# A change to a kernel

A Trainium2 kernel in raw Bass. Each change is traced through the code before it is run; then its result is given, and at the end why.

## The inputs

From the reference program:

~~~python
kernel_name = 'mk_macaron_d4_jaxref_r8_a52e1c'
~~~

The reference program's inputs, by name, type and shape:

~~~text
L0_attn_x: float32 [8, 256, 128]
L0_attn_w_qkv: float32 [128, 384]
L0_attn_w_out: float32 [128, 128]
L0_ffn_wqkv: float32 [2, 128, 1536]
L0_ffn_q_scale: float32 [2, 64]
L0_ffn_k_scale: float32 [2, 64]
L0_ffn_wo: float32 [2, 512, 128]
L0_ffn_ln_g: float32 [2, 128]
L0_ffn_ln_b: float32 [2, 128]
L0_ffn_w1: float32 [2, 128, 682]
L0_ffn_b1: float32 [2, 682]
L0_ffn_w2: float32 [2, 341, 128]
L0_ffn_b2: float32 [2, 128]
L1_attn_w_qkv: float32 [128, 384]
L1_attn_b_qkv: float32 [384]
L1_attn_w_out: float32 [128, 128]
L1_attn_b_out: float32 [128]
L1_ffn_W_fc: float32 [512, 128]
L1_ffn_W_proj: float32 [128, 512]
L2_attn_random_phases: float32 [128]
L2_attn_W_mag: float32 [128, 128]
L2_attn_b_mag: float32 [128]
L2_attn_W_q: float32 [128, 128]
L2_attn_b_q: float32 [128]
L2_attn_ln_g: float32 [512]
L2_attn_ln_b: float32 [512]
L2_attn_W1: float32 [256, 512]
L2_attn_b1: float32 [256]
L2_attn_W2: float32 [128, 256]
L2_attn_b2: float32 [128]
L2_ffn_W: float32 [128, 128]
L2_ffn_b: float32 [128]
L2_ffn_V_r: float32 [128, 32]
L2_ffn_C: float32 [128, 32]
L3_attn_gamma: float32 [128]
L3_attn_w_qkva: float32 [384, 128]
L3_ffn_ln1_g: float32 [128]
L3_ffn_ln1_b: float32 [128]
L3_ffn_ln2_g: float32 [128]
L3_ffn_ln2_b: float32 [128]
L3_ffn_mha_wq: float32 [2, 128, 16, 8]
L3_ffn_mha_bq: float32 [2, 16, 8]
L3_ffn_mha_wk: float32 [2, 128, 16, 8]
L3_ffn_mha_bk: float32 [2, 16, 8]
L3_ffn_mha_wv: float32 [2, 128, 16, 8]
L3_ffn_mha_bv: float32 [2, 16, 8]
L3_ffn_mha_wo: float32 [2, 16, 8, 128]
L3_ffn_mha_bo: float32 [2, 128]
L3_ffn_mha_rw: float32 [128, 2]
L3_ffn_mha_rb: float32 [2]
L3_ffn_ffn_rw: float32 [128, 8]
L3_ffn_ffn_rb: float32 [8]
L3_ffn_fw1: float32 [8, 128, 256]
L3_ffn_fw2: float32 [8, 256, 128]
~~~

## The kernel

This version passes the check below. Parts that the changes do not touch are left out, as marked.

~~~python
from contextlib import ExitStack
import numpy as np
import concourse.bass as bass
from concourse import mybir
F32 = mybir.dt.float32
BF16 = mybir.dt.bfloat16
U32 = mybir.dt.uint32
ALU = mybir.AluOpType
ACT = mybir.ActivationFunctionType
AXX = mybir.AxisListType.X
P = 128
BATCH, SEQ = 8, 256
# ... lines 13 to 24 left out
HEADS, KD = 16, P // 16
M_EXPERTS, EXPERTS, TOP_K, FF = 2, 8, 2, 2 * P
RANK = 32
def packed(parts):
    at, out = 0, {}
    for name, columns in parts:
# ... lines 31 to 39 left out
COL = {n: i for i, n in enumerate(COLUMNS)}
# ... lines 41 to 48 left out
PARTS, STACKS = 3, 4
SLOTS = ((0, 2), (1, 1), (2, 0), (0, 1), (1, 0), (0, 0))
RUNS = ((0, 3 * KD, PARTS * KD), (3, 2 * KD, (PARTS + 1) * KD), (5, KD + PARTS, (PARTS + 2) * KD))
# ... lines 52 to 65 left out
        self.sem, self.base = sem, base
    def at(self, n):
        return self.base + n
class Chain:
    def __init__(self, eng, sem):
        self.eng, self.sem, self.n = eng, sem, 0
# ... lines 72 to 74 left out
    def wait_ge(self):
        self.eng.wait_ge(self.sem, self.n)
class Arena:
    def __init__(self, whole, columns):
        self.whole, self.columns, self.used = whole, columns, 0
    def take(self, columns, rows=P):
        at = self.used
        self.used += columns
        assert self.used <= self.columns, (self.used, self.columns)
        return self.whole[0:rows, at:at + columns]
    def take_bf16(self, columns, rows=P):
        return self.take((columns + 1) // 2, rows).bitcast(BF16)
# ... lines 87 to 92 left out
class Kern:
    def __init__(self, nc, ctx, ins, out):
# ... lines 95 to 101 left out
        self.ident_b = self.sbuf("ident_b", [P, P], BF16)
        self.masks_b = self.sbuf("masks_b", [P, MASKS_N], BF16)
        self.minus = self.sbuf("minus", [PARTS * HEADS, SEQ], BF16)
# ... lines 105 to 107 left out
        self.ps = ctx.enter_context(nc.psum_tensor("ps", [P, BANKS, BANK], F32))
        self.scratch = nc.dram_tensor("scratch", (STACKS, 2 * (PARTS + 2), P, SEQ), BF16, kind="Internal").ap()
# ... lines 110 to 135 left out
        at, n = CONST[name]
# ... lines 137 to 140 left out
        at, n = W[group][name]
        return self.wt[group][:, at:at + n]
    def mm(self, o, lhsT, rhs, start=True, stop=True):
        return self.nc.tensor.matmul(o, lhsT, rhs, start=start, stop=stop, skip_group_check=True)
# ... lines 145 to 149 left out
    def sig(self, name, per):
        return self.k.flag(name, per)
    def wait_ge(self, eng, flag, n):
        if n > 0:
            eng.wait_ge(flag.sem, flag.at(n))
# ... lines 155 to 175 left out
    def sig(self, name, per):
        return self.k.flag(f"{self.tag}_{name}", per)
# ... lines 178 to 188 left out
        k, S, sd = self.k, self.k.nc.scalar, self.sd[:, chunk(c)]
# ... lines 190 to 192 left out
        S.activation(sd, sd, ACT.Exp, scale=-0.5).then_inc(self.inverted.sem, 1)
# ... lines 194 to 203 left out
    def tensor(self, eng, src_ready=None):
# ... lines 205 to 218 left out
    def vector(self, eng, ch, each=None):
# ... lines 220 to 225 left out
def shift_scalar(S, src, dst, cs):
    return S.activation(dst[0:64, cs], src[0:64, cs], ACT.Copy)
# ... lines 228 to 265 left out
class L0Attend(Stage):
    GROUPS, BLOCKS, TILES, OUT_AWAY, LATE, PAIRED, LAST = 2 * BATCH, 8, 4, 5, 10, 13, 13
    glu = None
    def __init__(self, k, l):
# ... lines 270 to 288 left out
        self.mx, self.negm, self.total, self.rinv = ([a.take(8) for _ in range(2)] for _ in range(4))
# ... lines 290 to 293 left out
        self.rooted, self.rn_ready, self.mixed = (self.sig(n, k_) for n, k_ in (("rooted", C), ("rn_ready", C), ("mixed", 32 * BATCH)))
        self.clamped, self.logged = self.sig("clamped", C), self.sig("logged", C)
        self.widened, self.spread, self.normed = self.sig("widened", BATCH), self.sig("spread", BATCH), self.sig("normed", G)
        self.valued, self.v_copied = self.sig("valued", self.TILES * C), self.sig("v_copied", self.TILES * C)
        self.half_scored = self.sig("half_scored", G - self.PAIRED)
        self.scored, self.topped, self.weighed, self.o_copied = (self.sig(n, G) for n in ("scored", "topped", "weighed", "o_copied"))
        self.exped, self.inverted, self.scaled, self.turned, self.turn_copied = (
            self.sig(n, 2 * G) for n in ("exped", "inverted", "scaled", "turned", "turn_copied"))
# ... lines 302 to 331 left out
    def project(self, eng, G, second):
# ... lines 333 to 338 left out
        if n >= 14:
            self.read(eng, n - (2 if second else 0))
            self.wait_ge(eng, self.v_copied, z - 2 if second else z - 3)
        elif n in (9, 13):
            self.wait_ge(eng, self.v_copied, 1 if n == 9 else 4)
# ... lines 344 to 346 left out
    def value(self, eng, v):
        k = self.k
        c, at = v // self.TILES, v % self.TILES * P
        self.read(eng, (3, 3, 3, 3, 12)[v] if v < 5 else 2 * v + 5)
        self.wait_ge(eng, self.v_copied, v if v in (2, 3) else v - 1)
        k.mm(k.ps[:, self.value_bank(v), :], self.H[c % 2][:, at:at + P], k.wp(self.w, "qkv")[:, 2 * INNER:3 * INNER]).then_inc(self.valued.sem, 1)
    def norm_sums(self, eng, c):
# ... lines 354 to 357 left out
        for half in range(2):
            for m in range(4):
                o = k.mm(k.ps[32 * m:32 * m + 32, 7, :], k.K("headsum"), self.sq[2 * m + half], start=half == 0, stop=half == 1)
        o.then_inc(self.norm_summed.sem, 1)
    def score(self, eng, G):
        k, mm = self.k, self.k.mm
        b, g, at = G // 2, G % 2, G // 2 % PER * SEQ
# ... lines 365 to 370 left out
        for js in ((0, 1), (2, 3)) if self.late(G) else ((0, 1, 2, 3),):
# ... lines 372 to 381 left out
            for t in range(2):
                for half in range(2):
                    for w in range(2):
                        q0 = at + t * P + w * WINDOW
                        for j in js:
                            rows = slice(32 * j, 32 * j + 32)
                            kb = y[rows, 4 + 2 * g + half, at:at + SEQ]
                            o = mm(self.scores(G, j)[w * WINDOW:(w + 1) * WINDOW, t * P:(t + 1) * P], y[rows, 2 * g + half, q0:q0 + WINDOW],
                                   self.keys(kb, w) if t else kb[:, 0:P], start=False, stop=half == 1)
# ... lines 391 to 398 left out
        ps = self.k.ps
# ... lines 400 to 402 left out
    def keys(self, y, w):
        parts = y.rearrange("p (x s) -> p x s", s=WINDOW)
        return parts[:, 2:4] if w else parts[:, 2:0:-1]
# ... lines 406 to 416 left out
    def turn(self, eng, q):
        k, G, p = self.k, q // 2, q % 2
        self.wait_ge(eng, self.scaled, q + 1)
# ... lines 420 to 422 left out
        if bank != 6:
            self.read(eng, self.BLOCKS * NCHUNK)
            self.wait_ge(eng, self.v_copied, min(G + 4, self.TILES * NCHUNK))
# ... lines 426 to 435 left out
    def weigh(self, eng, G):
        k, mm = self.k, self.k.mm
# ... lines 438 to 442 left out
        for p in range(2):
            pt = self.probT[(2 * G + p) % 4]
            for x, (t, s0, n) in enumerate(((0, 0, P), (1, 0, WINDOW), (1, WINDOW, WINDOW))):
# ... lines 446 to 460 left out
        k, ps = self.k, self.k.ps
# ... lines 462 to 513 left out
    def center(self, eng, c):
        self.wait_ge(eng, self.exped, 2 * self.GROUPS if c else 2 * self.GROUPS - 2)
        self.read(eng, self.BLOCKS * NCHUNK)
        self.wait_ge(eng, self.v_copied, self.TILES * NCHUNK)
# ... lines 518 to 533 left out
    def exps(self, eng, G, p):
        k, S = self.k, self.k.nc.scalar
        b, g = G // 2, G % 2
        rn = self.rn[b // PER % 2]
        if p == 0:
            self.wait_ge(eng, self.topped, G + 1)
# ... lines 540 to 560 left out
    def weighed_copy(self, eng, G):
# ... lines 562 to 567 left out
        k.nc.scalar.activation(self.oT[b % 2][:, 2 * g:2 * g + 2, :], k.ps[:, 6, :].rearrange("p (j s) -> p j s", j=2), ACT.Copy).then_inc(self.o_copied.sem, 1)
    def scalar(self, eng, ch):
        k, ps, S = self.k, self.k.ps, self.k.nc.scalar
        for G in self.steps():
# ... lines 572 to 574 left out
            if c is not None:
                self.wait_ge(eng, self.norm_summed, c + 1)
                S.activation(self.sums, ps[:, 7, :], ACT.Copy).then_inc(self.norm_copied.sem, 1)
# ... lines 578 to 629 left out
    def value_copy(self, eng, v):
        b = v // 2
        self.wait_ge(eng, self.valued, v + 1)
        self.wait_ge(eng, self.v_copied, v)
        self.wait_ge(eng, self.weighed, 2 * (b - 2))
        self.k.nc.vector.tensor_copy(self.va[b % 3][:, 2 * (v % 2), :], self.k.ps[:, self.value_bank(v), :]).then_inc(self.v_copied.sem, 1)
    def first_value(self, eng, v):
        self.wait_ge(eng, self.valued, v + 1)
        self.k.nc.scalar.activation(self.va[v // 2][:, 2 * (v % 2), :], self.k.ps[:, self.value_bank(v), :], ACT.Copy).then_inc(self.v_copied.sem, 1)
    def make_table(self, x):
        k, V, half = self.k, self.k.nc.vector, x % 2
        name = "qk"[x // 2]
        tab, col = self.tabs[x], k.C(f"L0_{name}s{self.l}_{half}")
        V.tensor_scalar(tab[:, 0, :], k.K(f"cos_{name}"), col, None, ALU.mult)
        V.tensor_scalar(tab[:, 1, :], k.K(f"sin_{name}"), col, -1.0 if half else 1.0, ALU.mult, ALU.mult)
# ... lines 645 to 649 left out
        G, at = q // 2, q % 2 * 4
# ... lines 651 to 658 left out
    def top(self, eng, ch, G):
# ... lines 660 to 662 left out
        ch.did(V.tensor_reduce(self.mx[G % 2].rearrange("p (y x t) -> p y x t", y=2, x=2), self.all_scores(G), AXX, ALU.max))
        ch.wait_ge()
        V.scalar_tensor_tensor(self.negm[G % 2].rearrange("p (j t) -> p j t", t=2), self.mx[G % 2].rearrange("p (j t) -> p j t", t=2), -1.0, rq,
                               ALU.mult, ALU.mult).then_inc(self.topped.sem, 1)
# ... lines 667 to 685 left out
        k, ps, V, l = self.k, self.k.ps, self.k.nc.vector, self.l
# ... lines 687 to 751 left out
    def scale(self, eng, q):
# ... lines 753 to 756 left out
        self.k.nc.gpsimd.tensor_tensor(pr, pr, rinv, ALU.mult).then_inc(self.scaled.sem, 1)
# ... lines 758 to 763 left out
    def sync(self, eng):
        for b in range(BATCH):
            va = self.va[b % 3]
            self.wait_ge(eng, self.v_copied, 2 * b + 2)
# ... lines 768 to 788 left out
class L0Glu(Stage):
# ... lines 790 to 808 left out
    def tensor(self, eng, ch):
        k, ps, mm = self.k, self.k.ps, self.k.mm
# ... lines 811 to 821 left out
        for c in range(NCHUNK):
# ... lines 823 to 829 left out
            for j, (at, n) in enumerate(HID_BLOCKS):
                m = mm(ps[:, 4 + c % 2, :], w2[0:n, j * P:(j + 1) * P], self.hh[c % 2][0:n, j * CHUNK:(j + 1) * CHUNK], start=j == 0, stop=j == 2)
            m.then_inc(self.down.sem, 1)
    def scalar(self, eng, ch):
        k, ps, S = self.k, self.k.ps, self.k.nc.scalar
        self.shift_low(3)
        for c in range(NCHUNK):
            for j, (at, n) in enumerate(HID_BLOCKS):
# ... lines 838 to 857 left out
        k, ps, V = self.k, self.k.ps, self.k.nc.vector
# ... lines 859 to 889 left out
class L0Scan(Stage):
# ... lines 891 to 902 left out
    def tensor(self, eng, ch):
        k, ps, mm = self.k, self.k.ps, self.k.mm
# ... lines 905 to 908 left out
        for i, (wn, dn) in enumerate((("kT", "dft_k1"), ("kT", "dft_k2"), ("vT", "dft_v1"), ("vT", "dft_v2"), ("qT", "dft_v1"), ("qT", "dft_v2"))):
# ... lines 910 to 936 left out
    def scalar(self, eng, ch):
        k, ps, S = self.k, self.k.ps, self.k.nc.scalar
        self.norm.scalar(eng)
        self.wait_ge(eng, self.folded, 1)
        S.activation(self.fold[:, 0:BANK], ps[:, 0, :], ACT.Copy)
        S.activation(self.fold[:, BANK:2 * BANK], ps[:, 1, :], ACT.Copy).then_inc(self.fold_copied.sem, 1)
        for c in range(NCHUNK):
            self.wait_ge(eng, self.keys, c + 1)
            S.activation(self.k1[:, chunk(c)], ps[:, 0, :], ACT.Copy).then_inc(self.copied.sem, 1)
            S.activation(self.t2[:, chunk(c)], ps[:, 1, :], ACT.Copy).then_inc(self.copied.sem, 1)
    def vector(self, eng, ch):
        k, ps, V = self.k, self.k.ps, self.k.nc.vector
# ... lines 949 to 978 left out
class Spike(Stage):
    takes_norm, next = True, None
    def __init__(self, k):
# ... lines 982 to 987 left out
        self.fired = [a.take_bf16(CHUNK) for _ in range(2 * SPIKE_STEPS)]
# ... lines 989 to 992 left out
        k, ps, mm = self.k, self.k.ps, self.k.mm
# ... lines 994 to 1022 left out
    def norm_tensor(self, eng, c, i):
# ... lines 1024 to 1026 left out
        for x, at in enumerate(((1, 4), (2, 4), (3, 2))):
# ... lines 1028 to 1032 left out
        for x, at in enumerate(((2, 1), (3, 1), (3, 3))):
            if (c, i) == at:
                n.mean(eng, x)
    def count(self, eng, c):
# ... lines 1037 to 1039 left out
        for i in range(SPIKE_STEPS):
            self.wait_ge(eng, self.spiked, SPIKE_STEPS * c + i + 1)
            k.mm(k.ps[:, 6 + c % 2, :], k.ident_b[:], self.fired[SPIKE_STEPS * (c % 2) + i], start=i == 0, stop=i == SPIKE_STEPS - 1).then_inc(self.counted.sem, 1)
            if c >= 2:
                self.norm_tensor(eng, c, i)
    def scalar(self, eng, ch):
        k, ps, S = self.k, self.k.ps, self.k.nc.scalar
# ... lines 1047 to 1050 left out
        for c in range(NCHUNK):
# ... lines 1052 to 1061 left out
            S.activation(self.y[:, chunk(c)], ps[:, 4 + c % 2, :], ACT.Copy).then_inc(self.copied.sem, 1)
# ... lines 1063 to 1083 left out
                ch.did(V.tensor_tensor(mem, fired[i - 1], u, ALU.add))
                ch.wait_ge()
                V.tensor_scalar(fired[i], mem, -1.0, None, ALU.is_lt).then_inc(self.spiked.sem, 1)
                if i < SPIKE_STEPS - 1:
                    ch.did(V.scalar_tensor_tensor(u, mem, BETA, y, ALU.mult, ALU.subtract))
                if c == NCHUNK - 1 and self.next is not None:
                    if i == 1:
                        self.add(eng, c - 1)
                    else:
                        self.next.norm.finish(eng, ch, i - 2)
            if c and (c < NCHUNK - 1 or self.next is None):
                self.add(eng, c - 1)
        self.add(eng, NCHUNK - 1)
    def add(self, eng, c):
        k, X = self.k, self.k.X[:, chunk(c)]
# ... lines 1099 to 1105 stand in the diff
    def __init__(self, k, name, group, tag, members, causal):
        super().__init__(k, name)
        a = self.arena
        self.group, self.tag, self.members, self.units, self.causal = group, tag, members, BATCH * members, causal
        self.h = a.take(TOKENS)
        self.whole = [a.take(TOKENS) for _ in range(self.STACKS)]
        self.buffer2 = self.whole[2:4]
        self.stacks = [t.bitcast(BF16).rearrange("p (x g s) -> p x g s", x=2, g=self.PAIRS) for t in self.whole]
        self.q, self.kk = [t[:, 0] for t in self.stacks], [t[:, 1] for t in self.stacks]
        self.qk = [a.take(2 * SEQ).rearrange("p (x s) -> p x s", x=2) for _ in range(2)]
        self.rest = a.take(2 * SEQ).rearrange("p (x s) -> p x s", x=2)
        self.parts = a.take_bf16(2 * PARTS * SEQ).rearrange("p (a s) -> p a s", a=2 * PARTS)
# ... lines 1118 to 1126 stand in the diff
        self.ctx = a.take(2 * P)
        self.ctxT = [a.take(SEQ) for _ in range(2)]
        self.scale = float(1.0 / np.sqrt(np.float32(KD)))
        self.n1 = P if causal else SEQ
        U, H = self.units, HEADS
        self.cleared, self.opened = self.sig("cleared", 1), self.sig("opened", 1)
# ... lines 1133 to 1139 stand in the diff
            self.sig(n, U) for n in ("raw_copied", "turned", "scaled", "turned_again", "ctx_copied"))
        self.summed, self.added = self.sig("summed", BATCH), self.sig("added", BATCH)
        self.loads = 2 * len(RUNS)
# ... lines 1143 to 1151 stand in the diff
        return g if s % 2 and 0 <= g < self.PAIRS * self.units else None
    def quad_at(self, s):
# ... lines 1154 to 1159 stand in the diff
    def follow(self, stage):
        if stage.takes_norm:
            self.next, stage.ahead = stage, True
            stage.norm.centers, stage.norm.means = (0, 1, 5, 6), (2, 3, 4, 7)
    def score_bank(self, s):
        return (0, 1, 5)[s % 3]
    def shifted_bank(self, h):
        return 2 + h % 3
    def is_unit(self, u):
        return 0 <= u < self.units
    def ends_batch(self, u):
        return self.is_unit(u) and u % self.members == self.members - 1
    def wait_out(self, eng, u):
        self.wait_ge(eng, self.added, (u + 1) // self.members)
    def project(self, eng, u):
# ... lines 1175 to 1177 left out
        for y, name in enumerate(("wq", "wk")):
            o = k.mm(k.ps[:, 7, y * SEQ:(y + 1) * SEQ], k.wp(self.group, name)[:, ms], self.h[:, bs])
        o.then_inc(self.projected.sem, 1)
    def bias(self, eng, u):
        k = self.k
        self.wait_ge(eng, self.projected, u + 1)
        self.wait_ge(eng, self.low, u - 1)
        for y, name in enumerate("qk"):
            o = k.nc.scalar.activation(self.qk[u % 2][:, y, :], k.ps[:, 7, y * SEQ:(y + 1) * SEQ], ACT.Identity, bias=k.C(f"{name}{self.tag}_{u % self.members}"))
        o.then_inc(self.biased.sem, 1)
    def heads_tensor(self, eng):
        k_, ps, mm, T, U = self.k, self.k.ps, self.k.mm, self.k.nc.tensor, self.units
        for s, k, i in self.steps():
            if s == 1 - 2 * HEADS:
                self.route_tensor(eng)
# ... lines 1193 to 1226 stand in the diff
                o.then_inc(self.valued.sem, 1)
            if i == 9 and self.is_unit(u):
                self.wait_ge(eng, self.scaled, u + 1)
                self.wait_ge(eng, self.v_copied, min(k + 1, U))
# ... lines 1231 to 1238 stand in the diff
                rows = slice(64 * e, 64 * e + self.ROWS)
                if i == 0:
                    stacked = self.stacked[k % self.STACKS]
                    eng.wait_ge(stacked.sem, stacked.at(16 * self.loads * (k // self.STACKS + 1)))
                self.wait_ge(eng, self.topped, s - 2)
                for t in range(2):
                    keys = SEQ if t else self.n1
                    o = mm(ps[:, self.score_bank(s), t * self.n1:t * self.n1 + keys], q[rows, i // 2, t * P:(t + 1) * P], kk[rows, i // 2, 0:keys])
                o.then_inc(self.scored.sem, 1)
            g = self.pair_at(s)
# ... lines 1249 to 1257 stand in the diff
                        rows = slice(64 * e, 64 * e + self.ROWS + PARTS)
                        o = mm(ps[:, self.shifted_bank(2 * g + e), at:at + cnt], kk[rows, x, t * P:(t + 1) * P], q[rows, x, st:st + cnt])
                        if t:
                            o.then_inc(self.shifted.sem, 1)
            w = self.quad_at(s)
            if w is not None:
                u, x = w // self.QUADS, w % self.QUADS
                self.wait_ge(eng, *((self.selected, 2 * w + 2) if self.causal else (self.exped, 4 * w + 4)))
                if w == 0:
                    self.wait_ge(eng, self.opened, 1)
                if x == 0:
                    self.wait_ge(eng, self.v_copied, u + 1)
                    self.wait_ge(eng, self.raw_copied, u)
                c, j = x // 2, x % 2
                for t, (st, cnt, at) in enumerate(((0, SEQ, 0), (SEQ - self.n1, self.n1, SEQ))):
                    for f in range(4):
                        h = 4 * x + f
                        v = self.va[u % 3][:, t * HEADS + h, (KD + 1) * (1 - j):(KD + 1) * (3 - j)]
                        o = mm(ps[32 * f:32 * f + 2 * (KD + 1), 6, c * SEQ + st:c * SEQ + st + cnt], v,
                               self.pt[(2 * w + f // 2) % 4][:, f % 2, at:at + cnt], start=j == 0 and t == 0, stop=j == 1 and t == 1)
                o.then_inc(self.weighed.sem, 1)
            c = self.norm_at(s, self.NORM_CENTERS)
            if c is not None:
                n = self.next.norm
                self.wait_ge(eng, self.topped, HEADS * U)
                self.wait_ge(eng, self.added, PER * (c + 1))
                n.center(c)
            c = self.norm_at(s, self.NORM_MEANS)
            if c is not None:
                self.wait_ge(eng, self.exped, HEADS * U)
                self.next.norm.mean(eng, c)
    def heads_scalar(self, eng):
        k_, ps, S = self.k, self.k.ps, self.k.nc.scalar
        for s, k, i in self.steps():
            if s == 1 - 2 * HEADS:
                self.route_scalar(eng)
# ... lines 1294 to 1306 stand in the diff
                if k == 0:
# ... lines 1308 to 1314 stand in the diff
            g = self.pair_at(s)
            if g is not None:
                both = SEQ + self.n1
                self.wait_ge(eng, self.weighed, (g - 4) // 2 + 1)
                for e in range(2):
                    self.wait_ge(eng, self.shifted, 2 * g + e + 1)
                    S.activation(self.pt[g % 4][:, e, 0:both], ps[:, self.shifted_bank(2 * g + e), 0:both], ACT.Exp, scale=self.scale).then_inc(self.exped.sem, 1)
            w = self.quad_at(s)
            if w is not None and w % self.QUADS == self.QUADS - 1:
                u = w // self.QUADS
                self.wait_ge(eng, self.weighed, w + 1)
                self.wait_ge(eng, self.turned, u)
                S.activation(self.raw, ps[:, 6, :], ACT.Copy).then_inc(self.raw_copied.sem, 1)
            c = self.norm_at(s, self.NORM_SQUARES)
            if c is not None:
                self.wait_overlaid(eng)
                self.next.norm.square(eng, c)
            c = self.norm_at(s, self.NORM_INVERTS)
            if c is not None:
                self.wait_overlaid(eng)
                self.next.norm.invert(eng, c)
# ... lines 1336 to 1342 stand in the diff
                ch.did(V.reciprocal(self.rinv, rows[:, :, :, KD]))
                ch.wait_ge()
                self.wait_ge(eng, self.turned_again, u)
                V.tensor_tensor(self.ctx.rearrange("p (a j d) -> p a j d", j=2, d=KD), rows[:, :, :, 0:KD],
                                self.rinv.unsqueeze(3).to_broadcast([P, HEADS, 2, KD]), ALU.mult).then_inc(self.scaled.sem, 1)
# ... lines 1348 to 1354 stand in the diff
                    for t, (st, end) in enumerate(((0, P), (P, 3 * P))):
                        o = V.tensor_tensor_reduce(self.masked[:, s % 3, st:end], ps[:, self.score_bank(s), st:end], self.k.mask_q[:, st:end], 1.0, MASKED, ALU.add, ALU.max, mx[:, t])
# ... lines 1357 to 1364 stand in the diff
            if c is not None:
                self.wait_overlaid(eng)
                self.next.norm.finish(eng, ch, c)
    def wait_overlaid(self, eng):
        self.wait_ge(eng, self.valued, self.units)
        self.wait_ge(eng, self.shifted, HEADS * (self.units - 2))
    def heads_gpsimd(self, eng, ch):
        G, U = self.k.nc.gpsimd, self.units
        for s, k, i in self.steps():
            g = self.pair_at(s)
            if self.causal and g is not None:
# ... lines 1376 to 1387 stand in the diff
                ch.wait_ge()
                ch.did(G.tensor_copy(parts[:, :, 1, :], self.mx_rest))
                ch.wait_ge()
                G.tensor_tensor(parts[:, :, 2, :], self.mx_rest, parts[:, :, 1, :], ALU.subtract).then_inc(self.mx_split.sem, 1)
            u = k + 2
            if i == (2 if u == 2 else 0) and self.is_unit(u):
                qk = self.qk[u % 2]
                self.wait_ge(eng, self.biased, u + 1)
                if u:
                    out = self.parts_out[(u - 1) % self.STACKS]
                    eng.wait_ge(out.sem, out.at(16 * ((u - 1) // self.STACKS + 1)))
                ch.did(G.tensor_copy(self.part(0), qk))
                ch.wait_ge()
                self.wait_ge(eng, self.low, u)
                ch.did(G.tensor_tensor(self.rest, qk, self.part(0), ALU.subtract))
                ch.wait_ge()
                ch.did(G.tensor_copy(self.part(1), self.rest))
                ch.wait_ge()
                G.tensor_tensor(self.part(2), self.rest, self.part(1), ALU.subtract).then_inc(self.low.sem, 1)
    def part(self, a):
        return self.parts[:, a:2 * PARTS - a:2 * PARTS - 1 - 2 * a, :]
# ... lines 1409 to 1421 stand in the diff
                scratch, out, stacked = self.k.scratch[i], self.parts_out[i], self.stacked[i]
                self.wait_ge(eng, self.low, u + 1)
                if turn:
                    eng.wait_ge(stacked.sem, stacked.at(16 * self.loads * turn))
                eng.dma_start(scratch[0:2 * PARTS].rearrange("a p s -> p a s"), self.parts).then_inc(out.sem, 16)
                eng.wait_ge(out.sem, out.at(16 * (turn + 1)))
                if u == 2:
                    self.last_norm.wait_done(eng, 3)
                    self.wait_prepared(eng)
                if u == 0 and self.r == 0:
                    eng.wait_ge(self.k.minus_stored, 16 * self.STACKS)
                self.wait_ge(eng, self.shifted, HEADS * (u - 3))
                rows = scratch.rearrange("a (r e g) s -> e (a r) (g s)", g=self.PAIRS, e=2)
                to = self.stacks[i].rearrange("p x g s -> p x (g s)")
                for slot, n, apart in RUNS:
                    for e in range(2):
# ... lines 1438 to 1443 stand in the diff
        return slice(u // self.members * SEQ, (u // self.members + 1) * SEQ)
    def wait_prepared(self, eng):
        pass
    def route_tensor(self, eng):
        pass
    def route_scalar(self, eng):
        pass
    def clear_values(self, eng, ch):
        G = self.k.nc.gpsimd
        for v in self.va:
            ch.did(G.memset(v, 0.0))
        ch.wait_ge()
        for v in self.va:
            m = G.memset(v[:, :, 2 * KD + 1:2 * KD + 2], 1.0)
# ... lines 1458 to 1460 left out
class L1Attend(SmallHeads):
# ... lines 1462 to 1510 left out
    def values_scalar(self, u):
        return self.k.nc.scalar.activation(self.va[u % 3][:, :, KD + 1:2 * KD + 1], self.k.ps[:, 7, 0:2 * P].rearrange("p (n d) -> p n d", d=KD), ACT.Copy)
    def context_scalar(self, eng, u):
        self.wait_ge(eng, self.summed, u - 1)
        self.k.nc.scalar.activation(self.ctxT[u % 2], self.k.ps[:, 7, 0:SEQ], ACT.Identity, bias=self.k.C("vL1_0")).then_inc(self.ctx_copied.sem, 1)
# ... lines 1516 to 1520 left out
class L2Ffn(Stage):
# ... lines 1522 to 1531 left out
        k, ps, mm = self.k, self.k.ps, self.k.mm
# ... lines 1533 to 1547 left out
    def scalar(self, eng, ch):
        k, ps, S = self.k, self.k.ps, self.k.nc.scalar
# ... lines 1550 to 1553 left out
        S.activation(self.wf, ps[:, 7, 0:P], ACT.Copy).then_inc(self.fold_copied.sem, 1)
# ... lines 1555 to 1577 left out
class L2Attend(Stage):
    def __init__(self, k):
# ... lines 1580 to 1597 left out
        (self.projected, self.sigmoided, self.offset, self.weighted, self.accumulated, self.am_logged, self.am_ready, self.parted, self.scanned,
         self.carried, self.scaled, self.crossed, self.retrieved, self.averaged, self.summed, self.dev_logged, self.dev_ready, self.down, self.added) = (
            self.sig(x, N) for x in (
                "projected", "sigmoided", "offset", "weighted", "accumulated", "am_logged", "am_ready", "parted", "scanned",
                "carried", "scaled", "crossed", "retrieved", "averaged", "summed", "dev_logged", "dev_ready", "down", "added"))
# ... lines 1603 to 1605 left out
        k, ps, mm = self.k, self.k.ps, self.k.mm
# ... lines 1607 to 1651 left out
    def sines(self, eng, n, r, sin_out, cos_out):
        S = self.k.nc.scalar
# ... lines 1654 to 1657 left out
        S.activation(cos_out, cos_out, ACT.Sin, bias=self.quarter, scale=-1.0).then_inc(self.sined.sem, 1)
    def scalar(self, eng, ch):
        k, ps, S = self.k, self.k.ps, self.k.nc.scalar
# ... lines 1661 to 1716 left out
    def weights(self, eng, n):
# ... lines 1718 to 1721 left out
        self.wait_ge(eng, self.scaled, n)
# ... lines 1723 to 1727 left out
    def vector(self, eng, ch):
        k, ps, V = self.k, self.k.ps, self.k.nc.vector
# ... lines 1730 to 1751 left out
        for n in range(NCHUNK + 1):
# ... lines 1753 to 1760 left out
            if n < NCHUNK:
# ... lines 1762 to 1770 left out
                TT(self.mi, self.mi, self.am, ALU.mult).then_inc(self.scaled.sem, 1)
# ... lines 1772 to 1775 left out
                self.wait_ge(eng, self.scaled, n + 1)
# ... lines 1777 to 1792 left out
    def gpsimd(self, eng, ch):
        G = self.k.nc.gpsimd
        self.wait_ge(eng, self.sined, 1)
        for n in range(NCHUNK):
# ... lines 1797 to 1805 left out
            self.wait_ge(eng, self.scaled, n + 1)
# ... lines 1807 to 1810 left out
class L3Scan(Stage):
    BANKS = (0, 2, 4), (6, 1, 3)
    def __init__(self, k):
# ... lines 1814 to 1820 left out
        (self.squared, self.summed, self.clamped, self.logged, self.rooted, self.scaled, self.projected, self.gated, self.opened, self.held) = (
            self.sig(x, N) for x in ("squared", "summed", "clamped", "logged", "rooted", "scaled", "projected", "gated", "opened", "held"))
    def tensor(self, eng, ch):
        k, ps, mm = self.k, self.k.ps, self.k.mm
# ... lines 1825 to 1828 left out
        for c in range(NCHUNK):
            self.wait_ge(eng, self.scaled, c + 1)
# ... lines 1831 to 1836 left out
        k, ps, S = self.k, self.k.ps, self.k.nc.scalar
# ... lines 1838 to 1850 left out
    def vector(self, eng, ch):
        k, ps, V = self.k, self.k.ps, self.k.nc.vector
# ... lines 1853 to 1860 left out
        for c in range(NCHUNK):
            h = self.h[:, chunk(c)]
            self.wait_ge(eng, self.rooted, c + 1)
            V.tensor_tensor(h, h, self.sd[:, chunk(c)], ALU.mult).then_inc(self.scaled.sem, 1)
# ... lines 1865 to 1877 left out
class Router:
# ... lines 1879 to 1894 left out
    def vector(self, eng, ch):
        s, k, V, e, mx = self.s, self.s.k, self.s.k.nc.vector, self.e, self.small
# ... lines 1897 to 1908 left out
        ch.did(V.tensor_reduce(mx, v, AXX, ALU.max))
        ch.wait_ge()
        V.tensor_tensor(v, v, mx.unsqueeze(2).to_broadcast([P, BATCH, e]), ALU.subtract).then_inc(self.shifted.sem, 1)
        s.wait_ge(eng, self.exped, 1)
        ch.did(V.tensor_reduce(mx, v, AXX, ALU.add))
        ch.wait_ge()
        ch.did(V.reciprocal(mx, mx))
        ch.wait_ge()
        ch.did(V.tensor_tensor(v, v, mx.unsqueeze(2).to_broadcast([P, BATCH, e]), ALU.mult))
        ch.wait_ge()
class L3Attend(SmallHeads):
# ... lines 1920 to 2017 left out
    def values_scalar(self, u):
        return self.k.nc.scalar.activation(self.va[u % 3][:, :, KD + 1:2 * KD + 1], self.k.ps[:, 7, 0:2 * P].rearrange("p (n d) -> p n d", d=KD),
                                           ACT.Copy, scale=self.mp[:, u:u + 1])
    def context_scalar(self, eng, u):
        self.wait_ge(eng, self.summed, u // M_EXPERTS)
        self.k.nc.scalar.activation(self.ctxT[u % M_EXPERTS], self.k.ps[:, 7, 0:SEQ], ACT.Identity, bias=self.bvp[:, u:u + 1]).then_inc(self.ctx_copied.sem, 1)
# ... lines 2024 to 2057 left out
        k, ps, mm = self.k, self.k.ps, self.k.mm
# ... lines 2059 to 2081 left out
        k, ps, S = self.k, self.k.ps, self.k.nc.scalar
# ... lines 2083 to 2090 left out
        k, ps, V = self.k, self.k.ps, self.k.nc.vector
# ... lines 2092 to 2153 left out
        at = eng.value_load(self.row_no[0:1, i:i + 1], min_val=0, max_val=(EXPERTS - 1) * EXPERT_N)
# ... lines 2155 to 2172 left out
def program(nc, ins, out, stages=tuple(range(12))):
    with ExitStack() as ctx:
# ... lines 2175 to 2184 left out
        with nc.Block() as block:
            @block.sync
            def _(eng):
# ... lines 2188 to 2195 left out
                for i in range(STACKS):
                    eng.dma_start(k.scratch[i, 2 * PARTS, 0:PARTS * HEADS], k.minus[:]).then_inc(k.minus_stored, 16)
                for n, s in enumerate(plan):
# ... lines 2199 to 2208 left out
            def _(eng):
# ... lines 2210 to 2212 left out
                for n, s in enumerate(plan):
# ... lines 2214 to 2217 left out
            def _(eng):
# ... lines 2219 to 2221 left out
                for n, s in enumerate(plan):
# ... lines 2223 to 2226 left out
            def _(eng):
# ... lines 2228 to 2230 left out
                for n, s in enumerate(plan):
# ... lines 2232 to 2235 left out
            def _(eng):
# ... lines 2237 to 2240 left out
                nc.gpsimd.tensor_copy(k.ident_b[:], k.K("ident"))
                nc.gpsimd.tensor_copy(k.masks_b[:], k.masks_f[:]).then_inc(k.ready, 1)
                for n, s in enumerate(plan):
# ... lines 2244 to 2246 left out
def constants():
# ... lines 2248 to 2257 left out
        own, before = np.where(key > inside + 32 * x, MASKED, 0.0), np.where(key < inside + 32 * x, MASKED, 0.0)
# ... lines 2259 to 2262 left out
    half = np.arange(0, L0_DIM, 2, dtype=f4)
    inv_freq = (f4(1.0) / f4(10000.0) ** (half / f4(L0_DIM))).astype(f4)
# ... lines 2265 to 2267 left out
    base = (half + f4(0.4 * L0_DIM)) / f4(1.4 * L0_DIM)
# ... lines 2269 to 2298 left out
def layout(a):
# ... lines 2300 to 2304 left out
    for l in range(DEPTH):
# ... lines 2306 to 2309 left out
        for half in range(2):
            for j, (at, n) in enumerate(HID_BLOCKS):
                v = np.zeros(P, f)
                v[:n] = a["L0_ffn_b1"][l][half * HID + at:half * HID + at + n]
                col[f"L0_b1{l}_{3 * half + j}"] = v
# ... lines 2315 to 2324 left out
    def by_feature(w_):
        return w_.reshape(-1, HEADS // 2, 2, KD).transpose(0, 3, 2, 1).reshape(-1, P)
# ... lines 2327 to 2366 left out
    for n, parts in g.items():
        out[n] = np.concatenate(parts, 1)
# ... lines 2369 to 2379 left out
~~~

## The check

Each version is built for the chip and then run in the instruction-level simulator with its race detector on. The run must end, and the outputs must be finite and agree with the reference within bounds. A version can fail by a data race, a semaphore race, a deadlock, NaN or inf, wrong values, a read of memory that it has not written, or a refusal by the build. The simulator fills memory that was never written with NaN and refuses most reads of bytes that still belong to an earlier tile.

## Change 1, to the kernel above

~~~diff
--- before.py
+++ after.py
@@ -1099,7 +1099,7 @@
         self.wait_ge(eng, self.counted, SPIKE_STEPS * (c + 1))
         k.nc.vector.scalar_tensor_tensor(X, k.ps[:, 6 + c % 2, :], 0.5 / SPIKE_STEPS, X, ALU.mult, ALU.add).then_inc(self.added.sem, 1)
 class SmallHeads(Stage):
-    PAIRS, QUADS, LAG = HEADS // 2, HEADS // 4, 25
+    PAIRS, QUADS, LAG = HEADS // 2, HEADS // 4, 17
     STACKS, ROWS = STACKS, KD * len(SLOTS)
     NORM_CENTERS, NORM_SQUARES, NORM_MEANS, NORM_INVERTS, NORM_FINISHES = (4, 6, 12), (25, 29, 30), (29, 38, 41), (31, 42, 44), (40, 44, 45)
     next = None
@@ -1118,9 +1118,9 @@
         self.masked = a.take_bf16(3 * 3 * P).rearrange("p (e s) -> p e s", e=3)
         self.va = [a.take(2 * HEADS * 3 * (KD + 1)).rearrange("p (n d) -> p n d", n=2 * HEADS) for _ in range(3)]
         self.mx = [a.take(2 * HEADS).rearrange("p (t h) -> p t h", t=2) for _ in range(2)]
-        self.mx_rest = a.take(2 * HEADS).rearrange("p (x g) -> p x g", x=4)
-        self.mx_parts = [a.take_bf16(2 * PARTS * HEADS).rearrange("p (x a g) -> p x a g", x=4, a=PARTS) for _ in range(2)]
-        self.mx_rows = [a.take_bf16(SEQ, PARTS * HEADS) for _ in range(2)]
+        self.mx_rest = a.take(HEADS).rearrange("p (x g) -> p x g", x=4)
+        self.mx_parts = [a.take_bf16(PARTS * HEADS).rearrange("p (x a g) -> p x a g", x=4, a=PARTS) for _ in range(2)]
+        self.mx_rows = [a.take_bf16(SEQ, PARTS * HEADS // 2) for _ in range(2)]
         self.pt = [a.take(2 * BANK).rearrange("p (h c) -> p h c", h=2) for _ in range(4)]
         self.raw = a.take(BANK)
         self.rinv = a.take(2 * HEADS).rearrange("p (a j) -> p a j", j=2)
@@ -1133,7 +1133,7 @@
         self.projected, self.biased, self.low = (self.sig(n, U) for n in ("projected", "biased", "low"))
         self.valued, self.v_copied = self.sig("valued", U), self.sig("v_copied", U)
         self.scored, self.topped = self.sig("scored", H * U), self.sig("topped", H * U)
-        self.mx_split, self.mx_turned, self.mx_copied = (self.sig(n, U) for n in ("mx_split", "mx_turned", "mx_copied"))
+        self.mx_split, self.mx_turned, self.mx_copied = (self.sig(n, 2 * U) for n in ("mx_split", "mx_turned", "mx_copied"))
         self.shifted, self.exped, self.selected = self.sig("shifted", H * U), self.sig("exped", H * U), self.sig("selected", self.PAIRS * U)
         self.weighed = self.sig("weighed", self.QUADS * U)
         self.raw_copied, self.turned, self.scaled, self.turned_again, self.ctx_copied = (
@@ -1143,9 +1143,9 @@
         turns = [(U + self.STACKS - 1 - i) // self.STACKS for i in range(self.STACKS)]
         self.parts_out = [self.sig(f"parts_out{i}", 16 * n) for i, n in enumerate(turns)]
         self.stacked = [self.sig(f"stacked{i}", 16 * self.loads * n) for i, n in enumerate(turns)]
-        self.mx_stacked = [self.sig(f"mx_stacked{i}", 32 * n) for i, n in enumerate(turns)]
+        self.mx_stacked = [self.sig(f"mx_stacked{i}", 64 * n) for i, n in enumerate(turns)]
     def steps(self):
-        for s in range(-2 * HEADS, HEADS * (self.units + 2) + 14):
+        for s in range(-2 * HEADS, HEADS * (self.units + 1) + 15):
             yield s, s // HEADS, s % HEADS
     def pair_at(self, s):
         g = (s - self.LAG) // 2
@@ -1154,6 +1154,9 @@
         s -= self.LAG + (7 if self.causal else 5)
         w = s // 4
         return w if s % 4 == 0 and 0 <= w < self.QUADS * self.units else None
+    def half_at(self, s):
+        y, at = divmod(s - 3, HEADS // 2)
+        return y - 1 if at == 0 and 0 <= y - 1 < 2 * self.units else None
     def norm_at(self, s, steps):
         t = s - HEADS * self.units
         return steps.index(t) if self.next is not None and t in steps else None
@@ -1193,34 +1196,37 @@
             u = k + 2
             if i == (2 if u == 2 else 0) and self.is_unit(u) and u >= 2:
                 self.wait_ge(eng, self.v_copied, k)
-                self.wait_ge(eng, self.ctx_copied, k - 3)
-                self.wait_out(eng, k - 4)
+                self.wait_ge(eng, self.ctx_copied, k - 2)
+                self.wait_out(eng, k - 3)
+                self.wait_ge(eng, self.mx_copied, 2 * k - 1)
                 if u == 2:
                     self.wait_prepared(eng)
                 self.project(eng, u)
-            u = k - 1
-            if i == 3 and self.is_unit(u):
-                self.wait_ge(eng, self.mx_split, u + 1)
+            y = self.half_at(s)
+            if y is not None:
+                u = y // 2
+                self.wait_ge(eng, self.mx_split, y + 1)
                 self.wait_ge(eng, self.biased, min(k + 3, U))
-                self.wait_ge(eng, self.ctx_copied, k - 3)
-                self.wait_out(eng, k - 4)
+                self.wait_ge(eng, self.v_copied, min(k if y % 2 else k + 1, U))
+                self.wait_ge(eng, self.ctx_copied, k - 2 if y % 2 else k - 1)
+                self.wait_out(eng, k - 3)
                 for t in range(2):
-                    o = mm(ps[0:PARTS * HEADS, 7, t * P:(t + 1) * P], self.mx_parts[u % 2][:, 2 * t:2 * t + 2].rearrange("p e a g -> p (e a g)"), k_.ident_b[:])
+                    o = mm(ps[0:PARTS * HEADS // 2, 7, t * P:(t + 1) * P], self.mx_parts[y % 2][:, 2 * t:2 * t + 2].rearrange("p e a g -> p (e a g)"), k_.ident_b[:])
                 o.then_inc(self.mx_turned.sem, 1)
-            u = k - 3
+            u = k - 2
             if i == 5 and self.is_unit(u):
                 self.wait_ge(eng, self.raw_copied, u + 1)
-                self.wait_ge(eng, self.mx_copied, min(k, U))
+                self.wait_ge(eng, self.mx_copied, min(2 * k, 2 * U))
                 self.wait_ge(eng, self.v_copied, min(k, U))
-                self.wait_out(eng, k - 4)
+                self.wait_out(eng, k - 3)
                 for t in range(2):
                     for c in range(2):
                         o = T.transpose(ps[:, 7, (2 * t + c) * P:(2 * t + c + 1) * P], self.raw[:, c * SEQ + t * P:c * SEQ + (t + 1) * P], k_.K("ident"))
                 o.then_inc(self.turned.sem, 1)
             if i == 7 and self.is_unit(k):
                 self.wait_ge(eng, self.biased, min(k + 3, U))
-                self.wait_ge(eng, self.mx_copied, k)
-                self.wait_ge(eng, self.scaled, k - 2)
+                self.wait_ge(eng, self.mx_copied, 2 * k)
+                self.wait_ge(eng, self.scaled, k - 1)
                 ms, b0 = self.member(k), k // self.members * SEQ
                 for t in range(2):
                     o = mm(ps[:, 7, t * P:(t + 1) * P], self.h[:, b0 + t * P:b0 + (t + 1) * P], k_.wp(self.group, "wv")[:, ms])
@@ -1231,8 +1237,9 @@
                 for t in range(2):
                     o = T.transpose(ps[:, 7, t * P:(t + 1) * P], self.ctx[:, t * P:(t + 1) * P], k_.K("ident"))
                 o.then_inc(self.turned_again.sem, 1)
-            if i == 11 and self.ends_batch(u):
+            if i == 13 and self.ends_batch(u):
                 self.wait_ge(eng, self.ctx_copied, u + 1)
+                self.wait_ge(eng, self.mx_copied, min(2 * k + 1, 2 * U))
                 self.out_tensor(u // self.members)
             if self.is_unit(k):
                 e, q, kk = i % 2, self.q[k % self.STACKS], self.kk[k % self.STACKS]
@@ -1249,9 +1256,9 @@
             if g is not None:
                 u, x = g // self.PAIRS, g % self.PAIRS
                 q, kk = self.q[u % self.STACKS], self.kk[u % self.STACKS]
-                if x == 0:
+                if x % (self.PAIRS // 2) == 0:
                     stacked = self.mx_stacked[u % self.STACKS]
-                    eng.wait_ge(stacked.sem, stacked.at(32 * (u // self.STACKS + 1)))
+                    eng.wait_ge(stacked.sem, stacked.at(64 * (u // self.STACKS) + (32 if x == 0 else 64)))
                 self.wait_ge(eng, self.exped, 2 * g - 1)
                 for t, (st, cnt, at) in enumerate(((0, SEQ, 0), (SEQ - self.n1, self.n1, SEQ))):
                     for e in range(2):
@@ -1294,13 +1301,14 @@
             u = k + 2
             if i == (2 if u == 2 else 0) and self.is_unit(u) and u >= 2:
                 self.bias(eng, u)
-            u = k - 1
-            if i == 3 and self.is_unit(u):
-                self.wait_ge(eng, self.mx_turned, u + 1)
-                if u >= 2:
-                    stacked = self.mx_stacked[(u - 2) % self.STACKS]
-                    eng.wait_ge(stacked.sem, stacked.at(32 * ((u - 2) // self.STACKS + 1)))
-                S.activation(self.mx_rows[u % 2], ps[0:PARTS * HEADS, 7, 0:SEQ], ACT.Copy).then_inc(self.mx_copied.sem, 1)
+            y = self.half_at(s)
+            if y is not None:
+                self.wait_ge(eng, self.mx_turned, y + 1)
+                if y >= 2:
+                    v = y // 2 - 1
+                    stacked = self.mx_stacked[v % self.STACKS]
+                    eng.wait_ge(stacked.sem, stacked.at(64 * (v // self.STACKS) + 32 * (y % 2 + 1)))
+                S.activation(self.mx_rows[y % 2], ps[0:PARTS * HEADS // 2, 7, 0:SEQ], ACT.Copy).then_inc(self.mx_copied.sem, 1)
             if i == 7 and self.is_unit(k):
                 self.wait_ge(eng, self.valued, k + 1)
                 self.wait_ge(eng, self.weighed, self.QUADS * (k - 2))
@@ -1308,7 +1316,7 @@
                     self.wait_ge(eng, self.cleared, 1)
                     self.wait_prepared(eng)
                 self.values_scalar(k).then_inc(self.v_copied.sem, 1)
-            u = k - 3
+            u = k - 2
             if i == 9 and self.is_unit(u):
                 self.wait_ge(eng, self.turned_again, u + 1)
                 self.context_scalar(eng, u)
@@ -1336,7 +1344,7 @@
     def heads_vector(self, eng, ch):
         ps, V = self.k.ps, self.k.nc.vector
         for s, k, i in self.steps():
-            u = k - 3
+            u = k - 2
             if i == 5 and self.is_unit(u):
                 self.wait_ge(eng, self.turned, u + 1)
                 rows = ps[:, 7, :].rearrange("p (a d) -> p a d", d=32)[:, :, 0:2 * (KD + 1)].rearrange("p a (j d) -> p a j d", j=2)
@@ -1348,7 +1356,7 @@
             if self.is_unit(k):
                 self.wait_ge(eng, self.scored, s + 1)
                 if i == 0:
-                    self.wait_ge(eng, self.mx_split, k - 1)
+                    self.wait_ge(eng, self.mx_split, 2 * k - 2)
                 at = self.PAIRS * (i % 2) + i // 2
                 mx = self.mx[k % 2][:, :, at:at + 1]
                 if self.causal:
@@ -1357,8 +1365,8 @@
                 else:
                     o = V.tensor_reduce(mx, ps[:, self.score_bank(s), :].rearrange("p (t s) -> p t s", t=2), AXX, ALU.max)
                 o.then_inc(self.topped.sem, 1)
-            u = k - 3
-            if i == 11 and self.ends_batch(u):
+            u = k - 2
+            if i == 13 and self.ends_batch(u):
                 self.wait_ge(eng, self.summed, u // self.members + 1)
                 self.out_vector(u // self.members)
             c = self.norm_at(s, self.NORM_FINISHES)
@@ -1376,12 +1384,12 @@
                 pt = self.pt[g % 4][:, :, 0:3 * P].rearrange("p h (b c) -> p h b c", b=3)[:, :, 0:3:2]
                 self.wait_ge(eng, self.exped, 2 * g + 2)
                 G.affine_select(pt, pt, [[0, 2], [0, 2], [1, P]], ALU.is_ge, 0.0, base=0, channel_multiplier=-1).then_inc(self.selected.sem, 1)
-            u = k - 1
-            if i == 0 and self.is_unit(u):
-                mx, parts = self.mx[u % 2], self.mx_parts[u % 2]
-                self.wait_ge(eng, self.topped, HEADS * (u + 1))
-                self.wait_ge(eng, self.mx_turned, u - 1)
-                mx = mx.rearrange("p t (e g) -> p (t e) g", e=2)
+            y = s // (HEADS // 2) - 1
+            if i % (HEADS // 2) == 0 and 0 <= y < 2 * U:
+                u, z = y // 2, y % 2
+                self.wait_ge(eng, self.topped, HEADS // 2 * (y + 1))
+                self.wait_ge(eng, self.mx_turned, y - 1)
+                mx, parts = self.mx[u % 2].rearrange("p t (e g) -> p (t e) g", e=2)[:, :, self.PAIRS // 2 * z:self.PAIRS // 2 * (z + 1)], self.mx_parts[z]
                 ch.did(G.tensor_copy(parts[:, :, 0, :], mx))
                 ch.wait_ge()
                 ch.did(G.tensor_tensor(self.mx_rest, mx, parts[:, :, 0, :], ALU.subtract))
@@ -1409,13 +1417,8 @@
     def sync(self, eng):
         U = self.units
         for k in range(-2, U + 1):
-            u = k - 1
-            if self.is_unit(u):
-                st, stacked = self.q[u % self.STACKS], self.mx_stacked[u % self.STACKS]
-                self.wait_ge(eng, self.mx_copied, u + 1)
-                for e in range(2):
-                    row, at = 64 * e + self.ROWS, e * PARTS * self.PAIRS
-                    eng.dma_start(st[row:row + PARTS], self.mx_rows[u % 2][at:at + PARTS * self.PAIRS, :]).then_inc(stacked.sem, 16)
+            if self.is_unit(k - 1):
+                self.store_maxima(eng, 2 * k - 1)
             u = k + 2
             if self.is_unit(u):
                 i, turn = u % self.STACKS, u // self.STACKS
@@ -1438,6 +1441,15 @@
                         row = 64 * e + KD * slot
                         pair = rows[e, 0:2 * apart].rearrange("(x r) c -> r x c", x=2)
                         eng.dma_start(to[row:row + n], pair[0:n]).then_inc(stacked.sem, 16)
+            if self.is_unit(k):
+                self.store_maxima(eng, 2 * k)
+    def store_maxima(self, eng, y):
+        u, half = y // 2, self.PAIRS // 2
+        st, stacked = self.q[u % self.STACKS], self.mx_stacked[u % self.STACKS]
+        self.wait_ge(eng, self.mx_copied, y + 1)
+        for e in range(2):
+            row, at = 64 * e + self.ROWS, e * PARTS * half
+            eng.dma_start(st[row:row + PARTS, y % 2 * half:(y % 2 + 1) * half, :], self.mx_rows[y % 2][at:at + PARTS * half, :]).then_inc(stacked.sem, 16)
     def member(self, u):
         return slice(u % self.members * P, (u % self.members + 1) * P)
     def tokens(self, u):
~~~

### Trace

1. Hunks in the diff's order.
 - `LAG` 25 to 17: moves the shifted pairs (banks 2-4), quads (bank 6) and exps; the `NORM_*` tuples are untouched context.
 - `mx_rest`, `mx_parts`, `mx_rows` are halved.
 - `mx_split/turned/copied` go to 2U; `mx_stacked` to 64 per turn.
 - `steps()` ends at `HEADS*(units+1)+15` instead of `HEADS*(units+2)+14`.
 - New `half_at`.
 - Tensor: bank-7 users get new waits; maxima are turned twice per unit; `u = k - 2`; output at i==13; pairs wait 32 or 64.
 - Scalar, vector and gpsimd follow by halves.
 - Sync: `store_maxima`, odd half before the load of unit k+2, even half after it.

2. Shapes. `mx_rest` is 16 columns = 4x4. `mx_parts` is 48 bf16 = 4x3x4. The slice `2t:2t+2` flattened gives 24 columns, so 24 PSUM partitions and 24 rows of `mx_rows`. The DMA takes `at = 12e`, 12 rows of 256, into `[3, 4, 256]`; source order (a g) equals destination order. Vector writes head i at `PAIRS*(i%2)+i//2`, so heads 0-7 fill g 0-3 of both e, exactly half z=0. The sizes agree, and the arena only shrinks.

3. Does `half_at` agree with gpsimd? s=11: divmod(8,8)=(1,0), y=0. s=19: y=1. Gpsimd at s=8 gives y=0 and at s=16 gives y=1, each three steps earlier. `topped >= 8(y+1)` is 8 and 16, already scored at s=7 and s=15. Last: y=2U-1 at k=U, i=3, inside the range. `mx[k%2]` is rewritten after `mx_split >= 2k-2`, both halves of unit k-2. Parts slot z waits `mx_turned >= y-1`, which covers y-2.

4. Bank 7 order in block k: project(k+2) i=0, half 2k-1 i=3, turned(k-2) i=5, value k i=7, turned_again(k-2) i=9, half 2k i=11, output i=13. Project waits `mx_copied >= 2k-1`, `ctx_copied >= k-2` and the earlier output. Half 2k-1 waits `biased`. Turned waits `mx_copied >= 2k`. Value waits `scaled >= k-1`. Half 2k waits `ctx_copied >= k-1` and `v_copied >= k+1`. Output waits `mx_copied >= 2k+1`.

5. Is half 2k-1 ordered behind the copy of half 2k-2 when no project runs? With members=2, U=16, k=15: no project, and u=12 ended no batch at k=14. But pair g with x=0 of unit k-1 is at s=16(k-1)+17, so k, i=1, and waits 32 on `mx_stacked`. Sync issued that DMA after `mx_copied >= 2k-1`. Ordered, through the DMA.

6. Can the wait for 32 be met by a mix of both halves' DMAs? Tensor waits 32 at i=1; the second half's matmul is at i=3 on the same queue, so its DMAs begin after the first 32 have arrived. Scalar's wait for 32 at even y is later still. Odd y waits 64, for which all four DMAs are needed. The row buffer `mx_rows[y%2]` was last read by the DMA of y-2, the one waited for. No mixture arises.

7. Does the early store collide with scoring or with the stack load? Scores read rows 64e to 64e+47; the maxima go to rows 64e+48 to 64e+50. The third run of the load also writes rows up to +50, but `mx_copied` follows `topped`, which follows `scored`, which waited for the whole `stacked` count. Closed.

8. Does the sync order block? Load of k+2 waits `low >= k+3` (project and bias at k, i=0) and `shifted >= 16(k-1)`. Unit k-2's last pair is at s=16(k-2)+31, block k-1, i=15. Store 2k-2, needed by tensor at k, i=1, stands after the load of k+1, whose needs lie in block k-1. No cycle.

9. Quads under the new lag: causal quad x=3 of unit u is at 16u+36, block u+2, i=4; raw copy at the same step; turned at i=5. Noncausal is i=2. The exp of pair g at 17+2g reuses the slot of g-4, whose quad w=(g-4)//2 is at or before 16+2g. These hold.

10. Does the shortened range still reach every scheduled action? The last value is s = 16(U+1)+14, so t = s-16U is at most 30. The output of U-1 at k=U+1, i=13 is t=29, reached. The old range reached t=45, exactly the last `NORM_FINISHES` entry. `norm_at` returns an index only if `t in steps`. With t at most 30: centers 4, 6, 12 run; squares 25, 29, 30 run; means run only 29 and lose 38, 41; inverts 31, 42, 44 are all lost; finishes 40, 44, 45 are all lost.

11. Does anything else run those actions? `follow` sets `self.next` for a stage with `takes_norm` and `stage.ahead = True`; `Spike` has `takes_norm = True`. In the printed lines the three chunks' mean, invert and finish are issued here only through `norm_at`. The body of the norm, the callers of `follow`, and possible overrides in the two subclasses are left out. An override in a subclass would be an escape, and none is shown.

12. Effect: tensor issues one of three means, scalar no invert, vector no finish. The following stage, told the norm was started ahead, waits for counts that include those chunks. Stage flags such as `wait_ge(flag, c + 1)` are cumulative, so missing increments leave such a wait short for ever. Had the stage not waited, it would use unnormalised chunks, but the counting flags make the stop likelier.

13. Weighing: the half-wise transfers, bank 7 and the DMA counts close. The lost norm steps happen on every schedule wherever `next` is set. The forecast is a hang in the stage after a `SmallHeads` stage, with wrong values as the less likely alternative.

Verdict before the run: it deadlocks (chance of passing: 7 in 100).

### Result

The version deadlocked.

~~~text
DeadlockException: Deadlock detected!
simulate(): machine quiescent with 39 timeline(s) still parked — deadlock:
  core 0 I-18006: parked on SemWait { wait: SyncWait { sync_type: semaphore, id: 157, ant_name: Some("up"), wait_mode: sem_ge_imm, wait_value: Some(65), wait_reg: None }, receive_overhead_ns: 8 }
  core 0 I-23369: parked on SemWait { wait: SyncWait { sync_type: semaphore, id: 166, ant_name: Some("copied"), wait_mode: sem_ge_imm, wait_value: Some(13), wait_reg: None }, receive_overhead_ns: 7 }
[cut]
~~~

## Trying a fix

Step 10 found it. The parked `up` wait for 65 and `copied` wait for 13 likely starve downstream of the chunks dropped by `steps()`; the message is cut, so the link is inferred. The range must again reach t=45, keeping the schedule `LAG` 17 and halved maxima.

~~~diff
--- before.py
+++ after.py
@@ -1146,5 +1146,5 @@
         self.mx_stacked = [self.sig(f"mx_stacked{i}", 64 * n) for i, n in enumerate(turns)]
     def steps(self):
-        for s in range(-2 * HEADS, HEADS * (self.units + 1) + 15):
+        for s in range(-2 * HEADS, HEADS * (self.units + 2) + 14):
             yield s, s // HEADS, s % HEADS
     def pair_at(self, s):
~~~

All entries of the five `NORM_*` tuples run again, in their old order. The added steps issue nothing else: units, halves, pairs and quads are bounded. The last exps fall at t=15 and the last output at t=29, so the tail meets fewer open users of banks 2 to 4. A left-out override or an ordering fault hidden by the stop, such as one in bank 7, remains the risk; the printed waits close those found. A pass is likely. Chance of passing: 82 in 100.

The patched version passed the check.

The pass confirms that restoring the range alone cures the fault, so the override that step 11 left open does not replace the lost calls. It does not show which flags the norm uses; the tie to `up` and `copied` was a guess at left-out lines. The patch gives up the shortened loop: the `NORM_*` steps keep their old places although `LAG` fell by 8. Lowering those tuples is another place to mend. The patched version was not run on a chip.

## Why change 1 failed

The rule is in `norm_at`: it answers only if `t in steps`, so an entry past the last `t` is skipped without an error. Before the change the range ended exactly at the last entry of `NORM_FINISHES`, which protected every entry. The Trainium skill's page on debugging hangs lists an unsatisfiable set of semaphore waits as a cause of kernel hangs, so a chip would hang too (not run).

The trace in hindsight. The forecast was right. Step 10 decided it by comparing the last `t` with each `NORM_*` tuple; steps 11 and 12 carried that to a stage waiting for work never issued, and rest on left-out lines: the norm's body, the callers of `follow` and possible subclass overrides. The results settle the doubt about an override, because altering only the range makes the version pass, and the choice between a stop and unnormalised values. The closures of bank 7, the half-wise transfers and the `mx_stacked` counts in steps 4 to 9 agree with the patched version, which keeps those lines.

To carry over. When a change shortens a software-pipelined loop, compare the new last step with every table of step numbers that the loop looks up, including tables the diff leaves untouched. An entry past the end drops its instructions and their semaphore increments silently.
